# A change to a kernel

A Trainium2 kernel in Tile for eight cores. Each change is traced through the code before it is run; then its result is given, and at the end why.

## The reference

~~~python
import numpy as np
import jax
import jax.numpy as jnp
def _softmax(x, axis=-1):
    return jax.nn.softmax(x, axis=axis)
def _gelu(x):
    return jax.nn.gelu(x, approximate=True)
def _silu(x):
    return jax.nn.silu(x)
def _sigmoid(x):
    return jax.nn.sigmoid(x)
def _layernorm(x, axis=-1, eps=1e-05):
    m = jnp.mean(x, axis=axis, keepdims=True)
    v = jnp.var(x, axis=axis, keepdims=True)
    return (x - m) / jnp.sqrt(v + eps)
def _scatter_add(tgt, idx, src, axis=0):
    return tgt.at[idx].add(src)
def _segment_sum(src, seg, n):
    return jax.ops.segment_sum(src, seg, n)
kernel_name = 'mk_prb_d1_jaxref_r8_4c99b2'
def setup_float32(seed: int=0):
    np.random.seed(seed)
    _w = jnp.asarray
    def _L0_attn_setup():
        import jax, jax.numpy as jnp
        import numpy as np
        B, T, H = (32, 64, 128)
        L = 64
        E = 256
        S = 128
        SQRT_S = float(np.sqrt(S))
        EPS = 1e-05
        def _rope(x):
            half = x.shape[-1] // 2
            pos = jnp.arange(x.shape[1], dtype=x.dtype)
            inv_freq = 10000.0 ** (jnp.arange(half, dtype=x.dtype) / half)
            sinusoid = pos[:, None] * inv_freq[None, :]
            sin = jnp.sin(sinusoid)[None, :, None, :]
            cos = jnp.cos(sinusoid)[None, :, None, :]
            x1, x2 = jnp.split(x, 2, axis=-1)
            return jnp.concatenate([x1 * cos - x2 * sin, x2 * cos + x1 * sin], axis=-1)
        key = jax.random.key(0)
        ks = jax.random.split(key, 9)
        return {'x': jax.random.normal(ks[0], (B, T, H), jnp.float32), 'ln_w': jnp.ones((H,), jnp.float32), 'ln_b': jnp.zeros((H,), jnp.float32), 'uv_w': jax.random.normal(ks[1], (2 * E + S, H), jnp.float32) * 0.02, 'uv_b': jnp.zeros((2 * E + S,), jnp.float32), 'gamma': jax.random.uniform(ks[2], (2, S), jnp.float32), 'beta': jax.random.uniform(ks[3], (2, S), jnp.float32), 'w': jax.random.uniform(ks[4], (2 * L - 1,), jnp.float32), 'o_w': jax.random.normal(ks[5], (H, E), jnp.float32) * 0.02, 'o_b': jnp.zeros((H,), jnp.float32)}
    _L0_attn_in = _L0_attn_setup()
    def _L0_ffn_setup():
        import jax, jax.numpy as jnp
        import numpy as np
        B, T, D, H, E, TOPK = (2, 256, 128, 512, 8, 2)
        def sq_relu(x):
            return jnp.square(jax.nn.relu(x))
        key = jax.random.key(0)
        ks = jax.random.split(key, 6)
        s = 0.02
        return {'x': jax.random.normal(ks[0], (B, T, D), dtype=jnp.float32), 'W_router': jax.random.normal(ks[1], (D, E), dtype=jnp.float32) * s, 'W_up': jax.random.normal(ks[2], (E, D, H), dtype=jnp.float32) * s, 'W_down': jax.random.normal(ks[3], (E, H, D), dtype=jnp.float32) * s, 'W_sh_up': jax.random.normal(ks[4], (D, H), dtype=jnp.float32) * s, 'W_sh_down': jax.random.normal(ks[5], (H, D), dtype=jnp.float32) * s}
    _L0_ffn_in = _L0_ffn_setup()
    _d = {'L0_attn_x': _L0_attn_in['x'], 'L0_attn_ln_w': _L0_attn_in['ln_w'], 'L0_attn_ln_b': _L0_attn_in['ln_b'], 'L0_attn_uv_w': _L0_attn_in['uv_w'], 'L0_attn_uv_b': _L0_attn_in['uv_b'], 'L0_attn_gamma': _L0_attn_in['gamma'], 'L0_attn_beta': _L0_attn_in['beta'], 'L0_attn_w': _L0_attn_in['w'], 'L0_attn_o_w': _L0_attn_in['o_w'], 'L0_attn_o_b': _L0_attn_in['o_b'], 'L0_ffn_W_router': _L0_ffn_in['W_router'], 'L0_ffn_W_up': _L0_ffn_in['W_up'], 'L0_ffn_W_down': _L0_ffn_in['W_down'], 'L0_ffn_W_sh_up': _L0_ffn_in['W_sh_up'], 'L0_ffn_W_sh_down': _L0_ffn_in['W_sh_down']}
    _x0 = _d['L0_attn_x']
    _d['L0_attn_x'] = jax.random.normal(jax.random.fold_in(jax.random.key(0), 1), (8, 512, 128), dtype=_x0.dtype)
    del _x0
    return _d
def reference_float32(L0_attn_x, L0_attn_ln_w, L0_attn_ln_b, L0_attn_uv_w, L0_attn_uv_b, L0_attn_gamma, L0_attn_beta, L0_attn_w, L0_attn_o_w, L0_attn_o_b, L0_ffn_W_router, L0_ffn_W_up, L0_ffn_W_down, L0_ffn_W_sh_up, L0_ffn_W_sh_down):
    def _L0_attn_ref(x, ln_w, ln_b, uv_w, uv_b, gamma, beta, w, o_w, o_b):
        import jax, jax.numpy as jnp
        import numpy as np
        B, T, H = (32, 64, 128)
        L = 64
        E = 256
        S = 128
        SQRT_S = float(np.sqrt(S))
        EPS = 1e-05
        def _rope(x):
            half = x.shape[-1] // 2
            pos = jnp.arange(x.shape[1], dtype=x.dtype)
            inv_freq = 10000.0 ** (jnp.arange(half, dtype=x.dtype) / half)
            sinusoid = pos[:, None] * inv_freq[None, :]
            sin = jnp.sin(sinusoid)[None, :, None, :]
            cos = jnp.cos(sinusoid)[None, :, None, :]
            x1, x2 = jnp.split(x, 2, axis=-1)
            return jnp.concatenate([x1 * cos - x2 * sin, x2 * cos + x1 * sin], axis=-1)
        Tq = x.shape[1]
        shortcut = x
        mu = jnp.mean(x, axis=-1, keepdims=True)
        var = jnp.mean(jnp.square(x - mu), axis=-1, keepdims=True)
        xn = (x - mu) / jnp.sqrt(var + EPS) * ln_w + ln_b
        uv = jax.nn.silu(xn @ uv_w.T + uv_b)
        u, v, base = (uv[..., :E], uv[..., E:2 * E], uv[..., 2 * E:])
        base = base[:, :, None, :] * gamma[None, None] + beta
        base = _rope(base)
        q, k = (base[:, :, 0, :], base[:, :, 1, :])
        qk = jnp.einsum('bis,bjs->bij', q, k)
        rel = jnp.arange(Tq)[None, :] - jnp.arange(Tq)[:, None] + (L - 1)
        bias = w[rel]
        kernel = jnp.square(jax.nn.relu(qk / SQRT_S + bias[None]))
        out = u * jnp.einsum('bij,bje->bie', kernel, v)
        return out @ o_w.T + o_b + shortcut
    def _L0_ffn_ref(x, W_router, W_up, W_down, W_sh_up, W_sh_down):
        import jax, jax.numpy as jnp
        import numpy as np
        B, T, D, H, E, TOPK = (2, 256, 128, 512, 8, 2)
        def sq_relu(x):
            return jnp.square(jax.nn.relu(x))
        Bb, Tt, Dd = x.shape
        x_flat = x.reshape(-1, Dd)
        N = x_flat.shape[0]
        logits = x_flat @ W_router
        probs = jax.nn.sigmoid(logits)
        topk_probs, topk_idx = jax.lax.top_k(probs, TOPK)
        topk_probs = topk_probs / (jnp.sum(topk_probs, axis=-1, keepdims=True) + 1e-06)
        combine = jnp.zeros((N, E), dtype=x.dtype).at[jnp.arange(N)[:, None], topk_idx].add(topk_probs)
        out = sq_relu(x_flat @ W_sh_up) @ W_sh_down
        for e in range(E):
            h = sq_relu(x_flat @ W_up[e])
            out = out + combine[:, e:e + 1] * (h @ W_down[e])
        return out.reshape(Bb, Tt, Dd)
    x = L0_attn_x
    xn = _layernorm(x, axis=-1)
    x = x + _L0_attn_ref(xn, L0_attn_ln_w, L0_attn_ln_b, L0_attn_uv_w, L0_attn_uv_b, L0_attn_gamma, L0_attn_beta, L0_attn_w, L0_attn_o_w, L0_attn_o_b) + _L0_ffn_ref(xn, L0_ffn_W_router, L0_ffn_W_up, L0_ffn_W_down, L0_ffn_W_sh_up, L0_ffn_W_sh_down)
    return x
_drawn_inputs = setup_float32
def setup_float32(seed=0):
    import zlib
    import numpy as np
    out = dict(_drawn_inputs(seed))
    spreads = {'L0_attn_ln_w': (1.0, 0.2),
     'L0_attn_ln_b': (0.0, 0.1),
     'L0_attn_uv_b': (0.0, 0.1),
     'L0_attn_o_b': (0.0, 2.0)}
    factors = {'L0_attn_gamma': 8.0,
     'L0_attn_beta': 4.405,
     'L0_ffn_W_router': 6.542,
     'L0_ffn_W_up': 6.291,
     'L0_ffn_W_down': 5.753,
     'L0_ffn_W_sh_up': 4.375,
     'L0_ffn_W_sh_down': 3.929}
    for name, (base, spread) in spreads.items():
        noise = np.random.default_rng([zlib.crc32(name.encode()), seed]).standard_normal(out[name].shape)
        drawn = base * np.exp(spread * noise) if base else spread * noise
        out[name] = jnp.asarray(drawn.astype(out[name].dtype))
    for name, factor in factors.items():
        out[name] = (out[name] * factor).astype(out[name].dtype)
    return out
def setup_inputs():
    return {k: jnp.asarray(v).astype(jnp.bfloat16) for k, v in setup_float32(0).items()}
def reference(**inputs):
    out = reference_float32(**{k: v.astype(jnp.float32) for k, v in inputs.items()})
    return jax.tree.map(lambda v: v.astype(jnp.bfloat16), out)
~~~

## The kernel

This version passes the check below.

~~~python
import numpy as np
import ml_dtypes
import concourse.bass as bass
from concourse import mybir
BF = mybir.dt.bfloat16
F32 = mybir.dt.float32
ACT = mybir.ActivationFunctionType
ALU = mybir.AluOpType
ALL8 = ("core_a", "core_b", "hbm")
INV_FREQ = (
    "0000803fe5cf933fd5b0aa3f501cc53fa99ee33ff46c034096c4174044422f40c2624a4021b6694061f1864061d49b4000f3b340"
    "58cdcf4055f7ef40e68d0a4100002041dfc338410a5d5541646376412a438e413148a441bcb5bd41d612db4172fbfc41d5111242"
    "b9ad284279c94242c0ef604257e0814295fa95426031ad420000c842d6f4e642265a05431efe1943f4d331433e5a4d432b236d43"
    "c5eb8843271d9e434a96b64327d9d243d87bf343d8950c446d5822443b793b44b77d584400007a4406599044b0b0a644a67dc044"
    "f148de4467580045fb351445b7262b4571a44545dc3b6445b8c78345672d98454ebbaf4588eeca458957ea45934e0746"
)
def input_shard_spec():
    return {"L0_attn_x": (ALL8, None, None)}
def host_constants():
    inv = np.frombuffer(bytes.fromhex(INV_FREQ), dtype="<f4")
    pos = np.arange(512, dtype=np.float32)
    ang = (pos[:, None] * inv[None, :]).astype(np.float32).astype(np.float64)
    sin, cos = np.sin(ang).T, np.cos(ang).T
    c = np.concatenate([cos, cos], 0)
    s = np.concatenate([-sin, sin], 0)
    ident = np.eye(128)
    perm = np.roll(np.eye(128), 64, axis=1)
    return np.concatenate([ident, perm, np.fliplr(ident), c, s], 1).astype(ml_dtypes.bfloat16)
ENG = mybir.EngineType
def nat(t):
    return t.rearrange("d (h p c) -> d h c p", h=2, p=128)
def hcp(t):
    return t.rearrange("d (h c) p -> d h c p", h=2)
def kernel(tc, ins, outs):
    nc = tc.nc
    x = ins["L0_attn_x"]
    out = outs[0]
    w_in = ins["L0_attn_w"]
    const = nc.inline_tensor(host_constants(), name="host_consts")
    wext = nc.dram_tensor("wext", [1024], BF)
    sqd = nc.dram_tensor("sqd", [8, 512], BF)
    eps = 1e-5
    inv_s = float(1.0 / np.sqrt(128.0))
    with (
        tc.sbuf_pool(name="w", bufs=1) as wp,
        tc.sbuf_pool(name="a", bufs=1) as ap,
        tc.sbuf_pool(name="h", bufs=8) as hp,
        tc.psum_pool(name="pacc", bufs=1) as pacc,
    ):
        pools = {}
        def sb(shape, dt=BF, name=None, pool=ap):
            return pool.tile(shape, dt, name=name)
        def ps(shape, dt=F32, name=None):
            return pools["now"].tile(shape, dt, name=name, tag="w")
        with tc.manual_schedule(engines={ENG.PE, ENG.Activation, ENG.DVE, ENG.Pool, ENG.SP}):
            x_sb = sb([128, 4, 128], name="x_sb")
            nc.sync.dma_start(
                out=x_sb[:].rearrange("p (h c) d -> p h (c d)", h=2),
                in_=x[0].rearrange("(h p c) d -> p h (c d)", h=2, p=128),
            )
            wr = wp.tile([128, 8], BF, name="wr")
            nc.scalar.dma_start(out=wr[:], in_=ins["L0_ffn_W_router"][:, :])
            cols = wp.tile([128, 11], BF, name="cols")
            nc.scalar.dma_start(out=cols[:, 9:10], in_=ins["L0_attn_ln_w"][:].unsqueeze(1))
            nc.scalar.dma_start(out=cols[:, 10:11], in_=ins["L0_attn_ln_b"][:].unsqueeze(1))
            nc.scalar.preload_act_table(ACT.Silu)
            cst = wp.tile([128, 1408], BF, name="cst")
            nc.sync.dma_start(out=cst[:, 0:384], in_=const[:, 0:384])
            ident, perm, flip = cst[:, 0:128], cst[:, 128:256], cst[:, 256:384]
            uvw = wp.tile([128, 5, 128], BF, name="uvw")
            nc.sync.dma_start(out=uvw[:], in_=ins["L0_attn_uv_w"][:, :].rearrange("(c p) h -> p c h", p=128))
            nc.sync.dma_start(out=cols[:, 0:5].unsqueeze(2), in_=bass.AP(ins["L0_attn_uv_b"], 0, [[1, 128], [128, 5], [1, 1]]), allow_slow_non_contiguous=True)
            nc.sync.dma_start(out=cols[:, 5:7].unsqueeze(2), in_=bass.AP(ins["L0_attn_gamma"], 0, [[1, 128], [128, 2], [1, 1]]), allow_slow_non_contiguous=True)
            nc.sync.dma_start(out=cols[:, 7:9].unsqueeze(2), in_=bass.AP(ins["L0_attn_beta"], 0, [[1, 128], [128, 2], [1, 1]]), allow_slow_non_contiguous=True)
            nc.gpsimd.dma_start(out=wext[0:448].unsqueeze(1), in_=bass.AP(w_in, 126, [[0, 448], [1, 1]]))
            nc.sync.dma_start(out=bass.AP(wext, 448, [[127, 2], [1, 127], [1, 1]]), in_=bass.AP(w_in, 126, [[0, 2], [-1, 127], [1, 1]]), allow_slow_non_contiguous=True)
            nc.gpsimd.dma_start(out=wext[702:1024].unsqueeze(1), in_=bass.AP(w_in, 0, [[0, 322], [1, 1]]))
            vb = wp.tile([1, 256], BF, name="vb")
            nc.gpsimd.dma_start(out=vb[:], in_=ins["L0_attn_uv_b"][256:512].unsqueeze(0))
            wup = wp.tile([128, 9, 512], BF, name="wup")
            wdn = wp.tile([128, 9, 4, 128], BF, name="wdn")
            nc.sync.dma_start(out=cst[:, 384:1408], in_=const[:, 384:1408])
            nc.sync.dma_start(out=wup[:, 8, :], in_=ins["L0_ffn_W_sh_up"][:, :])
            nc.sync.dma_start(out=wdn[:, 8], in_=ins["L0_ffn_W_sh_down"][:, :].rearrange("(p c) d -> p c d", c=4))
            toep = wp.tile([128, 896], BF, name="toep")
            nc.sync.dma_start(out=toep[:], in_=bass.AP(wext, 0, [[1, 128], [1, 896]]))
            ow = wp.tile([128, 256], BF, name="ow")
            ob = wp.tile([1, 128], BF, name="ob")
            nc.sync.dma_start(out=ow[:], in_=ins["L0_attn_o_w"][:, :])
            nc.sync.dma_start(out=ob[:], in_=ins["L0_attn_o_b"][:].unsqueeze(0))
            for g in range(4):
                es = slice(2 * g, 2 * g + 2)
                nc.sync.dma_start(out=wup[:, es, :], in_=ins["L0_ffn_W_up"][es, :, :].rearrange("e d h -> d e h"))
                nc.sync.dma_start(out=wdn[:, es], in_=ins["L0_ffn_W_down"][es, :, :].rearrange("e (p c) d -> p e c d", c=4))
            ones = wp.tile([128, 256], BF, name="ones")
            nc.vector.memset(ones[:], 1.0)
            nones = wp.tile([128, 128], BF, name="nones")
            nc.vector.memset(nones[:], -1.0 / 128.0)
            mhalf = wp.tile([128, 4], F32, name="mhalf")
            nc.vector.memset(mhalf[:], -0.5)
            phalf = wp.tile([128, 4, 2], F32, name="phalf")
            nc.vector.memset(phalf[:], 0.5)
            banks = [pacc.tile([128, 2, 256], F32, name=f"acc{h}") for h in range(2)]
            accs = [b[:].rearrange("p k n -> p (k n)")[:, 0:256].rearrange("p (k n) -> p k n", k=2) for b in banks]
            def warm(n):
                for _ in range(n):
                    nc.tensor.matmul(accs[1], lhsT=ones[:, 0:128], rhs=ones[:], start=True, stop=True)
            early = tc.psum_pool(name="pe", bufs=6)
            pools["now"] = early.__enter__()
            warm(11)
            pxT = ps([128, 4, 128], BF, "pxT")
            for k in range(4):
                nc.tensor.transpose(pxT[:, k, :], x_sb[:, k, :], ident)
            pcm = ps([128, 8], F32, "pcm")
            nc.tensor.matmul(pcm[:], lhsT=nones[:], rhs=wr[:], start=True, stop=True)
            warm(4)
            xT = sb([128, 4, 128], name="xT")
            nc.scalar.copy(xT[:], pxT[:])
            puvb = ps([128, 2, 128], BF, "puvb")
            nc.tensor.transpose(puvb[:, 0, :], uvw[:, 4, :], ident)
            nc.tensor.transpose(puvb[:, 1, :], uvw[:, 4, :], perm)
            puv = ps([128, 4, 128], BF, "puv")
            for k in range(4):
                nc.tensor.transpose(puv[:, k, :], uvw[:, k, :], ident)
            uvT = wp.tile([128, 6, 128], BF, name="uvT")
            nc.scalar.copy(uvT[:, 4:6, :], puvb[:])
            st = sb([128, 4, 6], F32, "st")
            mv = sb([128, 4, 2], F32, "mv")
            rr = sb([128, 2, 4], F32, "rr")
            rst = sb([128, 2, 4], F32, "rst")
            vec = wp.tile([128, 2, 11], F32, name="vec")
            cm = sb([128, 2, 8], name="cm", pool=wp)
            def stats(k):
                nc.vector.bn_stats(out=st[:, k, :], in_=x_sb[:, k, :])
            def aggr(k):
                nc.vector.bn_aggr(out=mv[:, k, :], in_=st[:, k, :])
            def var2(h):
                hs = slice(2 * h, 2 * h + 2)
                nc.vector.tensor_scalar(out=rr[:, 1, hs], in0=mv[:, hs, 1], scalar1=1.0 + eps, scalar2=eps * eps, op0=ALU.mult, op1=ALU.add)
                nc.gpsimd.tensor_tensor(out=rst[:, 1, hs], in0=rr[:, 1, hs], in1=mhalf[:, hs], op=ALU.pow)
            stats(0)
            stats(1)
            stats(2)
            aggr(0)
            aggr(1)
            stats(3)
            var2(0)
            aggr(2)
            aggr(3)
            nc.vector.tensor_copy(cm[:, 0, :], pcm[:])
            var2(1)
            nc.vector.tensor_scalar(out=rr[:, 0, :], in0=mv[:, :, 1], scalar1=eps, scalar2=None, op0=ALU.add)
            nc.gpsimd.tensor_tensor(out=rst[:, 0, :], in0=rr[:, 0, :], in1=mhalf[:], op=ALU.pow)
            nc.vector.tensor_tensor(out=cm[:, 1, :], in0=pcm[:], in1=cm[:, 0, :], op=ALU.subtract)
            x2 = sb([128, 4, 128], name="x2")
            px2 = [ps([128, 2, 128], BF, f"px2{h}") for h in range(2)]
            x2T = sb([128, 512], name="x2T")
            def x2_half(h):
                for k in (2 * h, 2 * h + 1):
                    nc.vector.tensor_scalar(out=x2[:, k, :], in0=x_sb[:, k, :], scalar1=mv[:, k, 0:1], scalar2=rst[:, 1, k : k + 1], op0=ALU.subtract, op1=ALU.mult)
                    nc.tensor.transpose(px2[h][:, k - 2 * h, :], x2[:, k, :], ident)
            def x2T_half(h, eng):
                o = nat(x2T[:])[:, h]
                i = px2[h][:]
                if eng is nc.scalar:
                    nc.scalar.activation(o, i, ACT.Identity, bias=vec[:, 0, 10:11], scale=vec[:, 0, 9:10])
                else:
                    nc.vector.tensor_scalar(out=o, in0=i, scalar1=vec[:, 0, 9:10], scalar2=vec[:, 0, 10:11], op0=ALU.mult, op1=ALU.add)
            x2_half(0)
            nc.vector.tensor_copy(vec[:, 0, 9:11], cols[:, 9:11])
            x2T_half(0, nc.scalar)
            nc.scalar.copy(uvT[:, 0:4, :], puv[:])
            warm(1)
            pr = ps([128, 48], F32, "pr")
            for k in range(4):
                for j, r in enumerate((wr[:], cm[:, 0, :], cm[:, 1, :])):
                    nc.tensor.matmul(pr[:, 8 * k : 8 * k + 8], lhsT=xT[:, k, :], rhs=r, start=j == 0, stop=j == 2)
            lg = sb([128, 4, 8], F32, "lg")
            x2_half(1)
            nc.vector.tensor_copy(lg[:], pr[:, 0:32].rearrange("p (k e) -> p k e", k=4))
            warm(8)
            top = sb([128, 4, 8], F32, "top")
            for k in range(2):
                nc.vector.max(out=top[:, k, :], in_=lg[:, k, :])
            nmr = sb([128, 4], F32, "nmr")
            nc.vector.scalar_tensor_tensor(out=nmr[:], in0=mv[:, :, 0], scalar=-1.0, in1=rst[:, 0, :], op0=ALU.mult, op1=ALU.mult)
            x2T_half(1, nc.vector)
            for k in range(2, 4):
                nc.vector.max(out=top[:, k, :], in_=lg[:, k, :])
            tl = sb([128, 4, 2], F32, "tl")
            nc.vector.tensor_tensor(out=tl[:], in0=top[:, :, 0:2], in1=rst[:, 0, :].unsqueeze(2).to_broadcast([128, 4, 2]), op=ALU.mult)
            nc.vector.tensor_copy(vec[:, 0, 0:9], cols[:, 0:9])
            nc.tensor.matmul(pr[:, 32:41], lhsT=perm, rhs=cols[:, 0:9], start=True, stop=True)
            xn = sb([128, 4, 128], name="xn")
            def norm(k, eng):
                eng.tensor_scalar(out=xn[:, k, :], in0=x_sb[:, k, :], scalar1=rst[:, 0, k : k + 1], scalar2=nmr[:, k : k + 1], op0=ALU.mult, op1=ALU.add)
            norm(0, nc.gpsimd)
            norm(1, nc.gpsimd)
            pba = [ps([128, 512], F32, f"pba{k}") for k in range(2)]
            nb = sb([128, 2, 512], name="nb")
            for k in range(2):
                nc.tensor.matmul(pba[k][:], lhsT=uvT[:, 4 + k, :], rhs=x2T[:], start=True, stop=True)
            th = sb([128, 4, 2], F32, "th")
            nc.scalar.activation(th[:], tl[:], ACT.Tanh, scale=0.5)
            nc.scalar.activation(nb[:, 0, :], pba[0][:], ACT.Silu, bias=vec[:, 0, 4:5])
            nc.vector.tensor_copy(vec[:, 1, 0:9], pr[:, 32:41])
            norm(2, nc.vector)
            norm(3, nc.vector)
            gb = sb([128, 2, 4], F32, "gb", wp)
            pb = sb([128, 4, 2], F32, "pb")
            psm = sb([128, 4], F32, "psm")
            pi = sb([128, 4], F32, "pi")
            cw = sb([128, 4, 2], F32, "cw")
            nc.vector.tensor_scalar(out=pb[:], in0=th[:], scalar1=0.5, scalar2=0.5, op0=ALU.mult, op1=ALU.add)
            nc.vector.tensor_copy(gb[:], vec[:, :, 5:9])
            nc.vector.scalar_tensor_tensor(out=psm[:], in0=pb[:, :, 0], scalar=1e-6, in1=pb[:, :, 1], op0=ALU.add, op1=ALU.add)
            nc.vector.tensor_scalar(out=gb[:, :, 0:4:2], in0=vec[:, :, 5:9:2], scalar1=inv_s, scalar2=None, op0=ALU.mult)
            nc.vector.reciprocal(pi[:], psm[:])
            nc.vector.tensor_tensor(out=cw[:], in0=pb[:], in1=pi[:].unsqueeze(2).to_broadcast([128, 4, 2]), op=ALU.mult)
            sq = sb([128, 4, 2], F32, "sq")
            nc.gpsimd.tensor_tensor(out=sq[:], in0=cw[:], in1=phalf[:], op=ALU.pow)
            resid = sb([128, 4, 128], F32, "resid")
            nc.gpsimd.tensor_tensor(out=resid[:], in0=x_sb[:], in1=xn[:], op=ALU.add)
            uT = sb([128, 2, 512], name="uT")
            pus = []
            for k in range(2):
                pu = ps([128, 512], F32, "pu")
                nc.tensor.matmul(pu[:], lhsT=uvT[:, k, :], rhs=x2T[:], start=True, stop=True)
                pus.append(pu)
            pxn = ps([128, 4, 128], BF, "pxn")
            for k in range(4):
                nc.tensor.transpose(pxn[:, k, :], xn[:, k, :], ident)
            xnT = sb([128, 512], name="xnT")
            nc.scalar.copy(nat(xnT[:]), hcp(pxn[:]))
            nc.scalar.activation(nb[:, 1, :], pba[1][:], ACT.Silu, bias=vec[:, 1, 4:5])
            v = sb([128, 4, 256], name="v")
            def mm_v(g):
                pv = ps([128, 2, 256], F32, "pv")
                nc.tensor.matmul(pv[:], lhsT=ones[0:1, 0:128], rhs=vb[:].unsqueeze(1).to_broadcast([1, 2, 256]), start=True, stop=False)
                for k in range(2):
                    nc.tensor.matmul(pv[:, k, :], lhsT=x2T[:, bass.ts(2 * g + k, 128)], rhs=uvT[:, 2:4, :], start=False, stop=k == 1)
                return pv
            def act_v(g, pv):
                nc.scalar.activation(v[:, 2 * g : 2 * g + 2, :], pv[:], ACT.Silu)
            def act_u(k):
                nc.scalar.activation(uT[:, k, :], pus[k][:], ACT.Silu, bias=vec[:, 0, k : k + 1])
            ra = [sb([128, 2, 512], name=f"rope{j}") for j in range(2)]
            qk = sb([128, 2, 512], name="qk")
            rope_t = cst[:, 384:1408].rearrange("p (k n) -> p k n", k=2)
            def rope_ts(j, k):
                nc.vector.tensor_scalar(out=ra[j][:, k, :], in0=nb[:, k, :], scalar1=gb[:, k, j : j + 1], scalar2=gb[:, k, 2 + j : 3 + j], op0=ALU.mult, op1=ALU.add)
            def rope_mul(j):
                nc.vector.tensor_tensor(out=ra[j][:], in0=ra[j][:], in1=rope_t, op=ALU.mult)
            def rope_add(j):
                nc.vector.tensor_tensor(out=qk[:, j, :], in0=ra[j][:, 0, :], in1=ra[j][:, 1, :], op=ALU.add)
            hsh = [sb([128, 4, 256], name=f"hsh{h}") for h in range(2)]
            def shared(h, g):
                p = ps([128, 2, 256], F32, "psh")
                for c in range(2):
                    nc.tensor.matmul(p[:, c, :], lhsT=wup[:, 8, 2 * g + c : 512 : 4], rhs=xnT[:, 256 * h : 256 * h + 256], start=True, stop=True)
                r = hp.tile([128, 2, 256], BF, name="rs", tag="r")
                nc.scalar.activation(r[:], p[:], ACT.Relu)
                return lambda eng=nc.vector: eng.tensor_tensor(out=hsh[h][:, 2 * g : 2 * g + 2, :], in0=r[:], in1=r[:], op=ALU.mult)
            def open_acc(h):
                nc.tensor.matmul(accs[h], lhsT=ones[0:1, 0:128], rhs=ob[:].unsqueeze(1).to_broadcast([1, 2, 128]), start=True, stop=False)
            def down(hh, e, h, last=False):
                for cs in ((0, 1), (2, 3)):
                    for t in range(2):
                        for c in cs:
                            nc.tensor.matmul(accs[h][:, t, :], lhsT=hh[:, c, t:256:2], rhs=wdn[:, e, c, :], start=False, stop=last and t == 1 and c == 3)
            pv0 = mm_v(0)
            warm(2)
            act_u(0)
            for k in range(2):
                rope_ts(0, k)
                rope_ts(1, k)
            s00 = shared(0, 0)
            act_v(0, pv0)
            act_u(1)
            warm(2)
            pv1 = mm_v(1)
            owT = wp.tile([128, 2, 128], BF, name="owT")
            po = ps([128, 2, 128], BF, "po")
            for k in range(2):
                nc.tensor.transpose(po[:, k, :], ow[:, bass.ts(k, 128)], ident)
            warm(1)
            m0 = sb([128, 4, 8], F32, "m0")
            m1 = sb([128, 4, 8], F32, "m1")
            sc = sb([128, 4, 8], name="sc")
            nc.vector.tensor_tensor(out=m0[:], in0=lg[:], in1=top[:, :, 0:1].to_broadcast([128, 4, 8]), op=ALU.is_equal)
            nc.vector.tensor_tensor(out=m1[:], in0=lg[:], in1=top[:, :, 1:2].to_broadcast([128, 4, 8]), op=ALU.is_equal)
            nc.vector.tensor_tensor(out=m0[:], in0=m0[:], in1=sq[:, :, 0:1].to_broadcast([128, 4, 8]), op=ALU.mult)
            nc.vector.tensor_tensor(out=m1[:], in0=m1[:], in1=sq[:, :, 1:2].to_broadcast([128, 4, 8]), op=ALU.mult)
            nc.vector.tensor_tensor(out=sc[:], in0=m0[:], in1=m1[:], op=ALU.add)
            s00()
            rope_mul(0)
            rope_add(0)
            nc.vector.tensor_copy(owT[:], po[:])
            psc = ps([8, 4, 128], BF, "psc")
            for k in range(4):
                nc.tensor.transpose(psc[:, k, :], sc[:, k, :], ident)
            scT = sb([8, 512], name="scT")
            nc.scalar.copy(nat(scT[:]), hcp(psc[:]))
            nc.sync.dma_start(out=sqd[:, :], in_=scT[:])
            scb = sb([128, 8, 512], name="scb")
            for e0, e1 in ((2, 4), (4, 8)):
                nc.sync.dma_start(out=scb[:, e0:e1, :], in_=bass.AP(sqd, 512 * e0, [[0, 128], [512, e1 - e0], [1, 512]]))
            s01 = shared(0, 1)
            act_v(1, pv1)
            s10 = shared(1, 0)
            s11 = shared(1, 1)
            xe = sb([128, 8, 512], name="xe")
            for h in (1, 0):
                hs = slice(256 * (1 - h), 256 * (1 - h) + 256)
                for e in range(2):
                    nc.tensor.matmul(banks[h][:, e, :], lhsT=ident[0:8, e : e + 1].to_broadcast([8, 128]), rhs=scT[:, hs], start=True, stop=True)
            for e in range(2):
                nc.vector.tensor_tensor(out=xe[:, e, 0:256], in0=xnT[:, 0:256], in1=banks[1][:, e, :], op=ALU.mult)
            nc.vector.tensor_tensor(out=xe[:, 0:2, 256:512], in0=xnT[:, 256:512].unsqueeze(1).to_broadcast([128, 2, 256]), in1=banks[0][:], op=ALU.mult)
            early.__exit__(None, None, None)
            late = tc.psum_pool(name="pl", bufs=3, reuse_waits="tile")
            pools["now"] = late.__enter__()
            kT = sb([128, 4, 512], name="kT")
            g_ = sb([128, 2, 512], name="g_")
            mines = [sb([128, 2, 128], name=f"mine{h}") for h in range(2)]
            units = [(0, 0), (1, 0), (0, 1), (1, 1)] + [(e, 0) for e in range(2, 8)] + [(e, 1) for e in range(2, 8)]
            hhs = {}
            pas = []
            def U(i):
                e, h = units[i]
                p = ps([128, 4, 256], F32, "pup")
                r = hp.tile([128, 4, 256], BF, name="r", tag="r")
                hh = hp.tile([128, 4, 256], BF, name="hh", tag="hh")
                for c in range(4):
                    nc.tensor.matmul(p[:, c, :], lhsT=wup[:, e, c:512:4], rhs=xe[:, e, 256 * h : 256 * h + 256], start=True, stop=True)
                for cs in (slice(0, 2), slice(2, 4)) if i >= len(units) - 2 else (slice(0, 4),):
                    nc.scalar.activation(r[:, cs, :], p[:, cs, :], ACT.Relu)
                    nc.vector.tensor_tensor(out=hh[:, cs, :], in0=r[:, cs, :], in1=r[:, cs, :], op=ALU.mult)
                hhs[i] = hh
            def D(i, last=False):
                down(hhs.pop(i), *units[i], last)
            pqs = []
            def PB(g):
                pqs.append(ps([128, 2, 512], F32, "pq"))
                for _ in range(3 if g == 0 else 0):
                    nc.tensor.matmul(pqs[g][:, 0, 0:256], lhsT=ones[:, 0:128], rhs=ones[:], start=True, stop=True)
                for k in range(2):
                    c = 2 * g + k
                    nc.tensor.matmul(pqs[g][:, k, :], lhsT=flip, rhs=toep[:, 384 - 128 * c : 896 - 128 * c], start=True, stop=False)
            def PS(g):
                for k in range(2):
                    nc.tensor.matmul(pqs[g][:, k, :], lhsT=qk[:, 1, bass.ts(2 * g + k, 128)], rhs=qk[:, 0, :], start=False, stop=True)
                r = hp.tile([128, 2, 512], BF, name="rk", tag="r")
                nc.scalar.activation(r[:], pqs[g][:], ACT.Relu)
                nc.vector.tensor_tensor(out=kT[:, 2 * g : 2 * g + 2, :], in0=r[:], in1=r[:], op=ALU.mult)
            def A(c):
                if c == 0:
                    pas.append(ps([128, 2, 512], F32, "pa"))
                for e in range(2):
                    nc.tensor.matmul(pas[0][:, e, :], lhsT=v[:, c, bass.ts(e, 128)], rhs=kT[:, c, :], start=c == 0, stop=c == 3)
            def O(h):
                for t in range(2):
                    for e in range(2):
                        nc.tensor.matmul(accs[h][:, t, :], lhsT=g_[:, e, 256 * h + t : 256 * h + 256 : 2], rhs=owT[:, e, :], start=False, stop=False)
            def X(e):
                nc.gpsimd.tensor_tensor(out=xe[:, e, :], in0=xnT[:], in1=scb[:, e, :], op=ALU.mult)
            def finish(h):
                nc.vector.tensor_tensor(out=mines[h][:], in0=accs[h], in1=resid[:, 2 * h : 2 * h + 2, :], op=ALU.add)
            rope_mul(1)
            s01()
            rope_add(1)
            s10(nc.gpsimd)
            s11(nc.gpsimd)
            PB(0)
            U(0)
            U(1)
            open_acc(0)
            down(hsh[0], 8, 0)
            for e in range(2, 8):
                X(e)
            PS(0)
            U(2)
            open_acc(1)
            down(hsh[1], 8, 1)
            PB(1)
            PS(1)
            D(0)
            D(1)
            U(3)
            A(0)
            A(1)
            D(2)
            U(4)
            A(2)
            A(3)
            U(5)
            nc.vector.tensor_tensor(out=g_[:, 0, :], in0=pas[0][:, 0, :], in1=uT[:, 0, :], op=ALU.mult)
            D(3)
            U(6)
            nc.vector.tensor_tensor(out=g_[:, 1, :], in0=pas[0][:, 1, :], in1=uT[:, 1, :], op=ALU.mult)
            D(4)
            U(7)
            D(5)
            for i in range(8, 16):
                U(i)
                D(i - 2, i - 2 == 9)
                if i == 8:
                    O(0)
                if i == 10:
                    O(1)
                if i == 11:
                    finish(0)
            D(14)
            D(15, True)
            finish(1)
            late.__exit__(None, None, None)
        every = ap.tile([128, 8, 256], BF, name="every0")
        got = nc.dram_tensor("got1", [8, 128, 256], BF)
        with tc.collective(replica_groups=[list(range(8))], shared_outs=[every[:], got[:, :, :]], sems=2) as cc:
            cc.remote_dma_broadcast_einops(every[:], mines[0][:].rearrange("p c d -> p (c d)"), remote_sem=cc.sems[0], repeat="R p f -> S p R f")
            cc.remote_dma_broadcast_einops(got[:, :, :], mines[1][:].rearrange("p c d -> p (c d)"), remote_sem=cc.sems[1], repeat="R p f -> S R p f")
            cc.wait_inc(cc.sems[0], 16, acquire=[every[:]])
            cc.wait_inc(cc.sems[1], 16, acquire=[got[:, :, :]])
        nc.sync.dma_start(out=out[:, 0:256, :].rearrange("r (p c) d -> p r (c d)", c=2), in_=every[:])
        nc.sync.dma_start(out=out[:, 256:512, :].rearrange("r (p c) d -> r p (c d)", c=2), in_=got[:, :, :])
~~~

## The check

Each version is built for the chip and then run in the instruction-level simulator with its race detector on. The run must end, and the outputs must be finite and agree with the reference within bounds. A version can fail by a data race, a semaphore race, a deadlock, NaN or inf, wrong values, a read of memory that it has not written, or a refusal by the build. The simulator fills memory that was never written with NaN and refuses most reads of bytes that still belong to an earlier tile. Tile gives a tile its slot at its first write; tiles of one tag take their slots in the order in which the code first writes them, while other ready work may be reordered; a deadlock over slots is found when the kernel is built.

## Change 1, to the kernel above

~~~diff
--- before.py
+++ after.py
@@ -27,10 +27,6 @@
     perm = np.roll(np.eye(128), 64, axis=1)
     return np.concatenate([ident, perm, np.fliplr(ident), c, s], 1).astype(ml_dtypes.bfloat16)
 ENG = mybir.EngineType
-def nat(t):
-    return t.rearrange("d (h p c) -> d h c p", h=2, p=128)
-def hcp(t):
-    return t.rearrange("d (h c) p -> d h c p", h=2)
 def kernel(tc, ins, outs):
     nc = tc.nc
     x = ins["L0_attn_x"]
@@ -54,15 +50,13 @@
             return pools["now"].tile(shape, dt, name=name, tag="w")
         with tc.manual_schedule(engines={ENG.PE, ENG.Activation, ENG.DVE, ENG.Pool, ENG.SP}):
             x_sb = sb([128, 4, 128], name="x_sb")
-            nc.sync.dma_start(
-                out=x_sb[:].rearrange("p (h c) d -> p h (c d)", h=2),
-                in_=x[0].rearrange("(h p c) d -> p h (c d)", h=2, p=128),
-            )
+            nc.sync.dma_start(out=x_sb[:, 0:2, :].rearrange("p c d -> p (c d)"), in_=x[0, 0:256].rearrange("(p c) d -> p (c d)", c=2))
+            nc.scalar.dma_start(out=x_sb[:, 2:4, :], in_=x[0, 256:512].rearrange("(c p) d -> p c d", c=2))
             wr = wp.tile([128, 8], BF, name="wr")
             nc.scalar.dma_start(out=wr[:], in_=ins["L0_ffn_W_router"][:, :])
             cols = wp.tile([128, 11], BF, name="cols")
             nc.scalar.dma_start(out=cols[:, 9:10], in_=ins["L0_attn_ln_w"][:].unsqueeze(1))
-            nc.scalar.dma_start(out=cols[:, 10:11], in_=ins["L0_attn_ln_b"][:].unsqueeze(1))
+            nc.gpsimd.dma_start(out=cols[:, 10:11], in_=ins["L0_attn_ln_b"][:].unsqueeze(1))
             nc.scalar.preload_act_table(ACT.Silu)
             cst = wp.tile([128, 1408], BF, name="cst")
             nc.sync.dma_start(out=cst[:, 0:384], in_=const[:, 0:384])
@@ -160,7 +154,7 @@
                     nc.vector.tensor_scalar(out=x2[:, k, :], in0=x_sb[:, k, :], scalar1=mv[:, k, 0:1], scalar2=rst[:, 1, k : k + 1], op0=ALU.subtract, op1=ALU.mult)
                     nc.tensor.transpose(px2[h][:, k - 2 * h, :], x2[:, k, :], ident)
             def x2T_half(h, eng):
-                o = nat(x2T[:])[:, h]
+                o = x2T[:, 0:256].rearrange("d (p c) -> d c p", c=2) if h == 0 else x2T[:, 256:512].rearrange("d (c p) -> d c p", c=2)
                 i = px2[h][:]
                 if eng is nc.scalar:
                     nc.scalar.activation(o, i, ACT.Identity, bias=vec[:, 0, 10:11], scale=vec[:, 0, 9:10])
@@ -231,7 +225,7 @@
             for k in range(4):
                 nc.tensor.transpose(pxn[:, k, :], xn[:, k, :], ident)
             xnT = sb([128, 512], name="xnT")
-            nc.scalar.copy(nat(xnT[:]), hcp(pxn[:]))
+            nc.scalar.copy(xnT[:], pxn[:].rearrange("d k p -> d (k p)"))
             nc.scalar.activation(nb[:, 1, :], pba[1][:], ACT.Silu, bias=vec[:, 1, 4:5])
             v = sb([128, 4, 256], name="v")
             def mm_v(g):
@@ -263,11 +257,11 @@
                 return lambda eng=nc.vector: eng.tensor_tensor(out=hsh[h][:, 2 * g : 2 * g + 2, :], in0=r[:], in1=r[:], op=ALU.mult)
             def open_acc(h):
                 nc.tensor.matmul(accs[h], lhsT=ones[0:1, 0:128], rhs=ob[:].unsqueeze(1).to_broadcast([1, 2, 128]), start=True, stop=False)
-            def down(hh, e, h, last=False):
+            def down(acc, hh, e, cols=(0, 1), start=False, last=False):
                 for cs in ((0, 1), (2, 3)):
-                    for t in range(2):
+                    for j, t in enumerate(cols):
                         for c in cs:
-                            nc.tensor.matmul(accs[h][:, t, :], lhsT=hh[:, c, t:256:2], rhs=wdn[:, e, c, :], start=False, stop=last and t == 1 and c == 3)
+                            nc.tensor.matmul(acc[:, j, :], lhsT=hh[:, c, 128 * t : 128 * t + 128], rhs=wdn[:, e, c, :], start=start and j + c == 0, stop=last and j == len(cols) - 1 and c == 3)
             pv0 = mm_v(0)
             warm(2)
             act_u(0)
@@ -300,7 +294,7 @@
             for k in range(4):
                 nc.tensor.transpose(psc[:, k, :], sc[:, k, :], ident)
             scT = sb([8, 512], name="scT")
-            nc.scalar.copy(nat(scT[:]), hcp(psc[:]))
+            nc.scalar.copy(scT[:], psc[:].rearrange("e k p -> e (k p)"))
             nc.sync.dma_start(out=sqd[:, :], in_=scT[:])
             scb = sb([128, 8, 512], name="scb")
             for e0, e1 in ((2, 4), (4, 8)):
@@ -322,23 +316,25 @@
             pools["now"] = late.__enter__()
             kT = sb([128, 4, 512], name="kT")
             g_ = sb([128, 2, 512], name="g_")
-            mines = [sb([128, 2, 128], name=f"mine{h}") for h in range(2)]
-            units = [(0, 0), (1, 0), (0, 1), (1, 1)] + [(e, 0) for e in range(2, 8)] + [(e, 1) for e in range(2, 8)]
+            mines = [sb([128, 2, 128], name="mine0")] + [sb([128, 1, 128], name=f"mine{h}") for h in (1, 2)]
+            residb = sb([128, 1, 128], F32, "residb")
+            units = [(0, 0, 256), (1, 0, 256), (0, 256, 256), (1, 256, 256)] + [(e, 0, 256) for e in range(2, 8)]
+            units += [(e, 256, 256) for e in range(2, 6)] + [(e, t, 128) for t in (256, 384) for e in (6, 7)]
             hhs = {}
             pas = []
             def U(i):
-                e, h = units[i]
-                p = ps([128, 4, 256], F32, "pup")
-                r = hp.tile([128, 4, 256], BF, name="r", tag="r")
-                hh = hp.tile([128, 4, 256], BF, name="hh", tag="hh")
+                e, t0, n = units[i]
+                p = ps([128, 4, n], F32, "pup")
+                r = hp.tile([128, 4, n], BF, name="r", tag="r")
+                hh = hp.tile([128, 4, n], BF, name="hh", tag="hh")
                 for c in range(4):
-                    nc.tensor.matmul(p[:, c, :], lhsT=wup[:, e, c:512:4], rhs=xe[:, e, 256 * h : 256 * h + 256], start=True, stop=True)
-                for cs in (slice(0, 2), slice(2, 4)) if i >= len(units) - 2 else (slice(0, 4),):
-                    nc.scalar.activation(r[:, cs, :], p[:, cs, :], ACT.Relu)
-                    nc.vector.tensor_tensor(out=hh[:, cs, :], in0=r[:, cs, :], in1=r[:, cs, :], op=ALU.mult)
+                    nc.tensor.matmul(p[:, c, :], lhsT=wup[:, e, c:512:4], rhs=xe[:, e, t0 : t0 + n], start=True, stop=True)
+                nc.scalar.activation(r[:], p[:], ACT.Relu)
+                nc.vector.tensor_tensor(out=hh[:], in0=r[:], in1=r[:], op=ALU.mult)
                 hhs[i] = hh
-            def D(i, last=False):
-                down(hhs.pop(i), *units[i], last)
+            def D(i, acc=None, cols=None, **kw):
+                e, t0, n = units[i]
+                down(accs[t0 // 256] if acc is None else acc, hhs[i], e, range(n // 128) if cols is None else cols, **kw)
             pqs = []
             def PB(g):
                 pqs.append(ps([128, 2, 512], F32, "pq"))
@@ -358,14 +354,15 @@
                     pas.append(ps([128, 2, 512], F32, "pa"))
                 for e in range(2):
                     nc.tensor.matmul(pas[0][:, e, :], lhsT=v[:, c, bass.ts(e, 128)], rhs=kT[:, c, :], start=c == 0, stop=c == 3)
-            def O(h):
-                for t in range(2):
+            def O(h, acc, cols=(0, 1)):
+                for j, t in enumerate(cols):
                     for e in range(2):
-                        nc.tensor.matmul(accs[h][:, t, :], lhsT=g_[:, e, 256 * h + t : 256 * h + 256 : 2], rhs=owT[:, e, :], start=False, stop=False)
+                        g = g_[:, e, t:256:2] if h == 0 else g_[:, e, 256 + 128 * t : 384 + 128 * t]
+                        nc.tensor.matmul(acc[:, j, :], lhsT=g, rhs=owT[:, e, :], start=False, stop=False)
             def X(e):
                 nc.gpsimd.tensor_tensor(out=xe[:, e, :], in0=xnT[:], in1=scb[:, e, :], op=ALU.mult)
-            def finish(h):
-                nc.vector.tensor_tensor(out=mines[h][:], in0=accs[h], in1=resid[:, 2 * h : 2 * h + 2, :], op=ALU.add)
+            def add(o, a, b):
+                nc.vector.tensor_tensor(out=o, in0=a, in1=b, op=ALU.add)
             rope_mul(1)
             s01()
             rope_add(1)
@@ -375,13 +372,13 @@
             U(0)
             U(1)
             open_acc(0)
-            down(hsh[0], 8, 0)
+            down(accs[0], hsh[0], 8)
             for e in range(2, 8):
                 X(e)
             PS(0)
             U(2)
             open_acc(1)
-            down(hsh[1], 8, 1)
+            down(accs[1], hsh[1], 8)
             PB(1)
             PS(1)
             D(0)
@@ -401,25 +398,41 @@
             D(4)
             U(7)
             D(5)
-            for i in range(8, 16):
+            for i in range(8, 13):
                 U(i)
-                D(i - 2, i - 2 == 9)
+                D(i - 2, last=i - 2 == 9)
                 if i == 8:
-                    O(0)
-                if i == 10:
-                    O(1)
+                    O(0, accs[0])
                 if i == 11:
-                    finish(0)
-            D(14)
-            D(15, True)
-            finish(1)
+                    add(mines[0][:], accs[0], resid[:, 0:2, :])
+            U(13)
+            O(1, accs[1], (0,))
+            D(11)
+            U(14)
+            D(12)
+            U(15)
+            D(13, accs[1], (0,))
+            U(16)
+            D(14, accs[1])
+            U(17)
+            D(15, accs[1], last=True)
+            add(mines[1][:], accs[1][:, 0:1, :], resid[:, 2:3, :])
+            add(residb[:], accs[1][:, 1:2, :], resid[:, 3:4, :])
+            D(13, accs[0], (1,), start=True)
+            O(1, accs[0], (1,))
+            D(16, accs[0])
+            D(17, accs[0], last=True)
+            add(mines[2][:], accs[0][:, 0:1, :], residb[:])
             late.__exit__(None, None, None)
         every = ap.tile([128, 8, 256], BF, name="every0")
-        got = nc.dram_tensor("got1", [8, 128, 256], BF)
-        with tc.collective(replica_groups=[list(range(8))], shared_outs=[every[:], got[:, :, :]], sems=2) as cc:
+        got = [ap.tile([64, 8, 256], BF, name=f"got{c}") for c in range(2)]
+        with tc.collective(replica_groups=[list(range(8))], shared_outs=[every[:]] + [g[:] for g in got], sems=3) as cc:
             cc.remote_dma_broadcast_einops(every[:], mines[0][:].rearrange("p c d -> p (c d)"), remote_sem=cc.sems[0], repeat="R p f -> S p R f")
-            cc.remote_dma_broadcast_einops(got[:, :, :], mines[1][:].rearrange("p c d -> p (c d)"), remote_sem=cc.sems[1], repeat="R p f -> S R p f")
+            for j in range(2):
+                cc.remote_dma_broadcast_einops(got[j][:], mines[1 + j][:, 0, :], remote_sem=cc.sems[1 + j], repeat="R (q c) f -> S q R (c f)", sizes={"c": 2})
             cc.wait_inc(cc.sems[0], 16, acquire=[every[:]])
-            cc.wait_inc(cc.sems[1], 16, acquire=[got[:, :, :]])
+            for j in range(2):
+                cc.wait_inc(cc.sems[1 + j], 16, acquire=[got[j][:]])
         nc.sync.dma_start(out=out[:, 0:256, :].rearrange("r (p c) d -> p r (c d)", c=2), in_=every[:])
-        nc.sync.dma_start(out=out[:, 256:512, :].rearrange("r (p c) d -> r p (c d)", c=2), in_=got[:, :, :])
+        for j in range(2):
+            nc.sync.dma_start(out=out[:, 256 + 128 * j : 384 + 128 * j, :].rearrange("r (p c) d -> p r (c d)", c=2), in_=got[j][:])
~~~

### Trace

1. The diff, hunk by hunk.
   - `nat` and `hcp` are removed.
   - `x_sb` is loaded by two DMAs (SP and ACT), the second half in `(c p)` order. The `ln_b` column moves to the Pool queue.
   - `x2T_half` gets one view per half. `xnT` and `scT` become plain copies.
   - `down` takes an accumulator, columns and `start`, and slices `hh` contiguously.
   - There are 18 units, four of them 128 wide. `mines` is three tiles, and `residb` is new.
   - `O` takes an accumulator and columns. `finish` becomes `add`.
   - The tail reuses `accs[0]` for tokens 384..511.
   - The collective has three semaphores and two SBUF receivers `got0` and `got1` of [64, 8, 256].

2. Which token sits where in `x_sb`? In half 0, `(p c)` with c=2 puts token 2p+c at `x_sb[p, c]`. In half 1, `(c p)` puts token 256+128c+p at `x_sb[p, 2+c]`. The two DMAs write chunks 0:2 and 2:4, which are disjoint. `stats(2)` reads a chunk that the ACT-queue DMA writes, and Tile tracks that dependency. `cols[:, 10:11]` has one writer, now on Pool, before `vec[:, 0, 9:11]` is copied.

3. Is `x2T` still in token order? For h=0 the view `d (p c) -> d c p` sends (c, p) to 2p+c, so transposed chunk 1, partition 3 lands at 7, which is token 7. For h=1, (c, p) lands at 256+128c+p, its own token. All 512 columns are written. RoPE, q, k, v, u and the Toeplitz bias index in natural order, so their order agrees.

4. `xnT` now holds column 128k+p. In half 0 that is token 2p+k; in half 1 it is natural. `scT` uses the same order, and `sqd` and `scb` inherit it. The early gates multiply `xnT[:, 0:256]` by `banks[1]`, which is made from `scT[:, 0:256]`, and the other half by `banks[0]`. The gates and tokens therefore match. The removed helpers have no caller left: all three uses were in these hunks.

5. Do the down-projections select the right tokens? `hh[:, c, 128*t : 128*t + 128]` with t=1 in half 0 gives tokens 2p+1 on partition p, which is where `resid[:, 1]` has them. In half 1, t=1 gives 384+p, as does `resid[:, 3]`. `O(0, ...)` reads natural-order `g_` with `t:256:2`, giving 2p+t. `O(1, ...)` reads `384 + 128 * t - 128` onward, giving 256+128t+p. Every contribution to a column names the same token.

6. Is each term added once? Units 0,1,4..9 are half 0, and units 2,3,10..13 are half 1 at width 256. Units 14,15 start at 256 and units 16,17 at 384.
   - The loop i=8..12 issues D(6)..D(10). The first trip also issues `O(0, accs[0])`. Trip 11 issues D(9) with `last`, then the add into `mines[0]`.
   - `accs[0]` thus has bias, shared, D0, D1, D4..D9 and O(0).
   - `accs[1]` column 0 gets bias, shared, D2, D3, D10..D12, D13 column 0, O(1) column 0, D14 and D15: experts 0..7.
   - Column 1 lacks expert 5, the attention output and experts 6,7. The last group puts exactly these into `accs[0][:, 0, :]`. `residb` carries the rest with bias and residual, so nothing is doubled.

7. Can the new `start=True` erase live sums? In `D(13, accs[0], (1,), start=True)`, j=0 and c=0 is the only matmul satisfying `j + c == 0`. It clears the written bits of bank `acc0`, as the Trainium skill's PSUM page describes for a whole bank. The add into `mines[0]` reads the former contents earlier in program order, and Tile's write-after-read dependency holds PE back. The first matmul overwrites column 0; c=1, 2, 3, O(1), D16 and D17 add to it. Column 1 is left alone and not read again. `accs[1]` gets no second start.

8. Does the `stop` flag leave a read open? D15's last matmul, which writes column 0 of `accs[1]`, carries the stop, while `residb` reads column 1. For the hardware, the Trainium skill's PSUM page measures `last_mm` as having no effect and allows a synchronised read in mid-group. The DVE reads wait on PE's writes to that bank, and PE has no later write to `acc1`.

9. Slots: `hhs[i]` replaces `pop`, but release follows the accessors. Unit 13 keeps its `hh` through the last D(13). Units 14..17 need four slots out of eight, and those belonged to units 6..9, which are finished by then. No cycle arises. PSUM: `late` has 3 slots of two banks plus two accumulators, 8 banks. A [128, 4, 128] fp32 tile is 2048 B, one bank. Four closed 128-column groups in it only overwrite disjoint columns, so a later start's bit clear loses no data.

10. New operands: each `add` has one PSUM input and one SBUF input, with equal shapes [128, 1, 128] for the narrow ones. `residb` is written before `mines[2]` is computed. SBUF grows by roughly 9 KiB on a load near half the partition, so no sum is needed.

11. The collective. `mines[1 + j][:, 0, :]` is [128, 128], and `R (q c) f -> S q R (c f)` with c=2 sends source row 2q+c to partition q, slot R, columns 128c+f. The sizes are 64, 8 and 256, matching `got`. Does this step partitions in a later dim? The destination does not: c runs inside the row. On the source, q steps two partitions and c one. The Trainium skill's DMA page says a non-leading SBUF dim that steps partitions mis-addresses. Yet q and c are adjacent and in order, so the source is also just 128 partitions by 128 elements with partition as dim 0. Which form the einops call emits is not printed. No printed line forces the split form, so this stays a risk and not a finding.

12. Each receiver has its own semaphore with a wait of 16 and an `acquire` on that tile before the SP store, so no count is shared between streams. `got0` and `got1` have distinct names in pool `a`, as `every0` does. The output view `r (p c) d -> p r (c d)` places (q, R, c) at token 256+128j+2q+c of rank R, matching block j.

13. Weighing: layouts, expert sums, bank reuse and slots all close. The riskiest new access is the remote broadcast that folds partition pairs. Its element order is closed by `"R (q c) f -> S q R (c f)"` against the store's `(p c)`, and only its lowering is open. The forecast is a pass, with wrong values or a refusal at that call as the alternative.

Verdict before the run: it passes the check (chance of passing: 77 in 100).

### Result

The version passed the check.

## Why change 1 passed

A near version gave wrong values:

~~~text
AssertionError: relative error 8.802409e-01 > 2e-2
assert 0.8802409458660921 < 0.02
~~~

From that version to this one (the hunks that bear on the fault; 7 others are left out):

~~~diff
--- before.py
+++ after.py
@@ -55,13 +51,11 @@
         with tc.manual_schedule(engines={ENG.PE, ENG.Activation, ENG.DVE, ENG.Pool, ENG.SP}):
             x_sb = sb([128, 4, 128], name="x_sb")
-            nc.sync.dma_start(
-                out=x_sb[:].rearrange("p (h c) d -> p h (c d)", h=2),
-                in_=x[0].rearrange("(h p c) d -> p h (c d)", h=2, p=128),
-            )
+            nc.sync.dma_start(out=x_sb[:, 0:2, :].rearrange("p c d -> p (c d)"), in_=x[0, 0:256].rearrange("(p c) d -> p (c d)", c=2))
+            nc.scalar.dma_start(out=x_sb[:, 2:4, :], in_=x[0, 256:512].rearrange("(c p) d -> p c d", c=2))
             wr = wp.tile([128, 8], BF, name="wr")
             nc.scalar.dma_start(out=wr[:], in_=ins["L0_ffn_W_router"][:, :])
             cols = wp.tile([128, 11], BF, name="cols")
             nc.scalar.dma_start(out=cols[:, 9:10], in_=ins["L0_attn_ln_w"][:].unsqueeze(1))
-            nc.scalar.dma_start(out=cols[:, 10:11], in_=ins["L0_attn_ln_b"][:].unsqueeze(1))
+            nc.gpsimd.dma_start(out=cols[:, 10:11], in_=ins["L0_attn_ln_b"][:].unsqueeze(1))
             nc.scalar.preload_act_table(ACT.Silu)
             cst = wp.tile([128, 1408], BF, name="cst")
@@ -232,5 +226,5 @@
                 nc.tensor.transpose(pxn[:, k, :], xn[:, k, :], ident)
             xnT = sb([128, 512], name="xnT")
-            nc.scalar.copy(nat(xnT[:]), hcp(pxn[:]))
+            nc.scalar.copy(xnT[:], pxn[:].rearrange("d k p -> d (k p)"))
             nc.scalar.activation(nb[:, 1, :], pba[1][:], ACT.Silu, bias=vec[:, 1, 4:5])
             v = sb([128, 4, 256], name="v")
@@ -264,9 +258,9 @@
             def open_acc(h):
                 nc.tensor.matmul(accs[h], lhsT=ones[0:1, 0:128], rhs=ob[:].unsqueeze(1).to_broadcast([1, 2, 128]), start=True, stop=False)
-            def down(hh, e, h, last=False):
+            def down(acc, hh, e, cols=(0, 1), start=False, last=False):
                 for cs in ((0, 1), (2, 3)):
-                    for t in range(2):
+                    for j, t in enumerate(cols):
                         for c in cs:
-                            nc.tensor.matmul(accs[h][:, t, :], lhsT=hh[:, c, t:256:2], rhs=wdn[:, e, c, :], start=False, stop=last and t == 1 and c == 3)
+                            nc.tensor.matmul(acc[:, j, :], lhsT=hh[:, c, 128 * t : 128 * t + 128], rhs=wdn[:, e, c, :], start=start and j + c == 0, stop=last and j == len(cols) - 1 and c == 3)
             pv0 = mm_v(0)
             warm(2)
@@ -359,12 +355,13 @@
                 for e in range(2):
                     nc.tensor.matmul(pas[0][:, e, :], lhsT=v[:, c, bass.ts(e, 128)], rhs=kT[:, c, :], start=c == 0, stop=c == 3)
-            def O(h):
-                for t in range(2):
+            def O(h, acc, cols=(0, 1)):
+                for j, t in enumerate(cols):
                     for e in range(2):
-                        nc.tensor.matmul(accs[h][:, t, :], lhsT=g_[:, e, 256 * h + t : 256 * h + 256 : 2], rhs=owT[:, e, :], start=False, stop=False)
+                        g = g_[:, e, t:256:2] if h == 0 else g_[:, e, 256 + 128 * t : 384 + 128 * t]
+                        nc.tensor.matmul(acc[:, j, :], lhsT=g, rhs=owT[:, e, :], start=False, stop=False)
             def X(e):
                 nc.gpsimd.tensor_tensor(out=xe[:, e, :], in0=xnT[:], in1=scb[:, e, :], op=ALU.mult)
-            def finish(h):
-                nc.vector.tensor_tensor(out=mines[h][:], in0=accs[h], in1=resid[:, 2 * h : 2 * h + 2, :], op=ALU.add)
+            def add(o, a, b):
+                nc.vector.tensor_tensor(out=o, in0=a, in1=b, op=ALU.add)
             rope_mul(1)
             s01()
@@ -419,10 +429,10 @@
         with tc.collective(replica_groups=[list(range(8))], shared_outs=[every[:]] + [g[:] for g in got], sems=3) as cc:
             cc.remote_dma_broadcast_einops(every[:], mines[0][:].rearrange("p c d -> p (c d)"), remote_sem=cc.sems[0], repeat="R p f -> S p R f")
-            for c in range(2):
-                cc.remote_dma_broadcast_einops(got[c][:], mines[1][:, c, :], remote_sem=cc.sems[1 + c], repeat="R (q c) f -> S q R (c f)", sizes={"c": 2})
+            for j in range(2):
+                cc.remote_dma_broadcast_einops(got[j][:], mines[1 + j][:, 0, :], remote_sem=cc.sems[1 + j], repeat="R (q c) f -> S q R (c f)", sizes={"c": 2})
             cc.wait_inc(cc.sems[0], 16, acquire=[every[:]])
-            for c in range(2):
-                cc.wait_inc(cc.sems[1 + c], 16, acquire=[got[c][:]])
+            for j in range(2):
+                cc.wait_inc(cc.sems[1 + j], 16, acquire=[got[j][:]])
         nc.sync.dma_start(out=out[:, 0:256, :].rearrange("r (p c) d -> p r (c d)", c=2), in_=every[:])
-        for c in range(2):
-            nc.sync.dma_start(out=out[:, 256 + 128 * c : 384 + 128 * c, :].rearrange("r (p c) d -> p r (c d)", c=2), in_=got[c][:])
+        for j in range(2):
+            nc.sync.dma_start(out=out[:, 256 + 128 * j : 384 + 128 * j, :].rearrange("r (p c) d -> p r (c d)", c=2), in_=got[j][:])
~~~

The easiest place to break is the token order of the second half. The tail now leaves as two blocks: the output store puts partition q, inner index c of `got[j]` at token 256+128j+2q+c, and `repeat="R (q c) f -> S q R (c f)"` fills that place from source partition 2q+c. So source partition p of block j must hold token 256+128j+p. The load `x[0, 256:512].rearrange("(c p) d -> p c d", c=2)` gives that order to `resid`; the plain `xnT` copy, `hh[:, c, 128 * t : 128 * t + 128]` and `256 + 128 * t : 384 + 128 * t` in `O` carry it into the sums.

The near version had the same split and store, but loaded with `(h p c)` and took `t:256:2`, so partition p, column c held token 256+2p+c. That row went to 256+128c+p: partition 1 of column 0, token 258, landed at row 257. By this count 254 of those 256 rows are misplaced, only 256 and 511 staying. The values are finite, so the check reports only "relative error 8.802409e-01 > 2e-2", which fits half the rows being shuffled. The deciding rule, that the order at load, in the slices and at store must agree, comes from the code.

The trace in hindsight. The forecast was right. Steps 2, 5 and 12 decided it: `(c p)` at the load, contiguous slices, and the store's 256+128j+2q+c name one token. Recounted: 18 units, each expert added once per column, one `start` in the reopened bank, eight PSUM banks, about 8.5 KiB more SBUF. The doubt of step 11, how the partition-pair fold is lowered, rested on unseen builder code; the pass settles it for build and simulator, and the chip was not run. The near version made the same call, and its message is explained without that fold.

To carry over. When a tile's output is split into row blocks sent apart, compute the token held by one odd partition of each block from the load, and compare it with the row the final store gives it.
